# A change to a kernel

A Trainium2 kernel in Tile. Each change is traced through the code before it is run; then its result is given, and at the end why.

## The inputs

From the reference program:

~~~python
kernel_name = 'mk_cond_resid_d2_seqx_r4_6b83bc'
~~~

The reference program's inputs, by name, type and shape:

~~~text
x: float32 [16, 256, 256]
cond_8: float32 [16, 8]
L0_cond_W_up: float32 [8, 512, 256]
L0_cond_b_up: float32 [8, 512]
L0_cond_W_gate: float32 [8, 512, 256]
L0_cond_b_gate: float32 [8, 512]
L0_cond_W_down: float32 [8, 256, 512]
L0_cond_b_down: float32 [8, 256]
L1_cond_skill_gate: float32 [8, 256, 1024]
L1_cond_skill_up: float32 [8, 256, 1024]
L1_cond_skill_down: float32 [8, 1024, 256]
L1_cond_shared_gate: float32 [256, 1024]
L1_cond_shared_up: float32 [256, 1024]
L1_cond_shared_down: float32 [1024, 256]
~~~

## The kernel

This version passes the check below.

~~~python
from contextlib import ExitStack
import concourse.bass as bass
import concourse.tile as tile
from concourse import mybir
from concourse._compat import with_exitstack
F32 = mybir.dt.float32
I32 = mybir.dt.int32
AF = mybir.ActivationFunctionType
ALU = mybir.AluOpType
AX = mybir.AxisListType
FLT_MAX = 3.4028234663852886e38
B, S, D, E = 16, 256, 256, 8
H0, H1 = 512, 1024
P = 128
KD = D // P
K0 = H0 // P
KP = H1 // P // 2
NPR = B // 2
NA = 2 * B
NP2 = (NA - E) // 2
N2 = 2 * S
W0 = KD * H0
OG = W0 + 2 * K0 + KD
F0 = OG + W0
SCALE = 1.0 / 12
SPINS = 6
STEPS = (
    ("X", "A11", "B11"),
    ("Y", "A12", "B21"),
    ("X", "S2", "T2"),
    ("Q", "S1", "nT1"),
    ("X", "nS3", "nT3"),
    ("Y", "A22", "nT4"),
    ("Q", "nS4", "B22"),
)
OPENS = (True, True, False, True, False, True, False)
A_AT = {"A11": 0, "A12": 1, "A21": 2, "A22": 3}
S_AT = {"S1": 0, "S2": 1, "nS3": 2, "nS4": 3}
C11, C21, C12, C22 = range(4)
B_AT = {"B11": 0, "B21": 1, "T2": 2, "B22": 3, "nT1": 4, "nT3": 5, "nT4": 6}
UP, SINGLE_UP = 2, 8
@with_exitstack
def kernel_body(
    ctx: ExitStack,
    tc: tile.TileContext,
    x: bass.AP,
    cond: bass.AP,
    w0: bass.AP,
    w0d: bass.AP,
    wq: bass.AP,
    wd: bass.AP,
    out: bass.AP,
):
    nc = tc.nc
    SP, POOL = mybir.EngineType.SP, mybir.EngineType.Pool
    ctx.enter_context(tc.manual_schedule())
    const = ctx.enter_context(tc.tile_pool(name="const", bufs=1))
    wp = ctx.enter_context(tc.tile_pool(name="wp", bufs=2))
    work = ctx.enter_context(tc.tile_pool(name="work", bufs=2))
    dram = ctx.enter_context(tc.tile_pool(name="dram", bufs=1, space=bass.MemoryType.DRAM))
    ps = ctx.enter_context(tc.tile_pool(name="ps", bufs=2, space=bass.MemoryType.PSUM))
    x1d = dram.tile([B, P, KD, S], F32, name="x1d")
    def bank(tag, name):
        return ps.tile([P, N2], F32, tag=tag, name=name, bufs=1 if tag in "AB" else 2)
    def square(name):
        return work.tile([P, NA, NA], F32, tag="bt", name=name, bufs=7)
    lg = const.tile([P, B, E], F32, name="lg")
    nc.sync.dma_start(lg.rearrange("p b e -> p (b e)"), cond.partition_broadcast(P))
    def x_load(pr):
        t = work.tile([P, KD, N2], F32, tag="x0", name=f"x_{pr}", bufs=3)
        nc.sync.dma_start(t, x[pr])
        return t
    xs = {0: x_load(0)}
    idle = work.tile([P, N2], F32, tag="cp", name="idle", bufs=6)
    nc.vector.memset(idle, 1.0)
    spin = bank("Y", "spin")
    for _ in range(SPINS):
        nc.tensor.matmul(spin, lhsT=idle[:, :P], rhs=idle, start=True, stop=True)
    em8 = const.tile([P, E], F32, name="em8")
    for e in range(E):
        nc.vector.memset(em8[:, e : e + 1], float(e - E))
    em8b = em8.unsqueeze(1).to_broadcast([P, B, E])
    num = const.tile([P, NA], F32, name="num")
    for i in range(NA):
        nc.gpsimd.memset(num[:, i : i + 1], float(i))
    def over_experts(t):
        return t.unsqueeze(2).to_broadcast([P, B, E])
    ats = const.tile([P, NA], F32, name="ats")
    idx1 = const.tile([P, B], I32, name="idx1")
    def as_index(dst, src, shift, most):
        nc.vector.tensor_scalar(dst, src, float(shift), float(most), ALU.add, ALU.min)
    def first_largest(t, k):
        m = const.tile([P, B], F32, name=f"m_{k}")
        nc.vector.tensor_reduce(m, t, AX.X, ALU.max)
        cand = const.tile([P, B, E], F32, name=f"cand_{k}")
        nc.vector.tensor_tensor(cand, t, over_experts(m), ALU.is_equal)
        nc.vector.tensor_tensor(cand, cand, em8b, ALU.mult)
        at = ats[:, bass.ts(k, B)]
        nc.vector.tensor_reduce(at, cand, AX.X, ALU.min)
        return m, at
    m1, at1 = first_largest(lg, 0)
    as_index(idx1, at1, E, E - 1)
    exs_i = const.tile([P, NA], I32, name="exs_i")
    bs_i = const.tile([P, NA], I32, name="bs_i")
    wsort = const.tile([P, NA], F32, name="wsort")
    nwsort = const.tile([P, NA], F32, name="nwsort")
    def choices():
        hot = [const.tile([P, B, E], F32, name=f"hot_{k}") for k in range(2)]
        nc.vector.tensor_tensor(hot[0], em8b, over_experts(at1), ALU.is_equal)
        lg2 = const.tile([P, B, E], F32, name="lg2")
        nc.vector.tensor_scalar(lg2, hot[0], -2.0, 1.0, ALU.mult, ALU.add)
        nc.vector.scalar_tensor_tensor(lg2, lg2, FLT_MAX, lg, ALU.mult, ALU.min)
        _, at2 = first_largest(lg2, 1)
        nc.vector.tensor_tensor(hot[1], em8b, over_experts(at2), ALU.is_equal)
        nc.vector.tensor_scalar(ats, ats, float(-E), -1.0, ALU.max, ALU.min)
        rw = const.tile([P, B, E], F32, name="rw")
        nc.vector.tensor_tensor(rw, lg, over_experts(m1), ALU.subtract)
        nc.scalar.activation(rw, rw, AF.Exp)
        tot = const.tile([P, B], F32, name="tot")
        nc.vector.tensor_reduce(tot, rw, AX.X, ALU.add)
        nc.vector.reciprocal(tot, tot)
        nc.vector.tensor_tensor(rw, rw, over_experts(tot), ALU.mult)
        wts = const.tile([P, 2, B], F32, name="wts")
        for k in range(2):
            nc.vector.tensor_tensor(hot[k], rw, hot[k], ALU.mult)
            nc.vector.tensor_reduce(wts[:, k, :], hot[k], AX.X, ALU.add)
        den = const.tile([P, B], F32, name="den")
        nc.vector.tensor_tensor(den, wts[:, 0, :], wts[:, 1, :], ALU.add)
        nc.vector.reciprocal(den, den)
        wsc = const.tile([P, 2, B], F32, name="wsc")
        for k in range(2):
            nc.vector.tensor_tensor(wts[:, k, :], wts[:, k, :], den, ALU.mult)
        nc.vector.tensor_scalar(wsc, wts, SCALE, None, ALU.mult)
        nc.vector.scalar_tensor_tensor(wts, wts, 1.0 - SCALE, wsc, ALU.mult, ALU.add)
        return wts.rearrange("p k b -> p (k b)")
    def rows_of(t):
        return t.unsqueeze(2).to_broadcast([P, NA, NA])
    def cols_of(t):
        return t.unsqueeze(1).to_broadcast([P, NA, NA])
    def small(name):
        return const.tile([P, NA], F32, name=name)
    def order_of_work(wts):
        tt, red = nc.vector.tensor_tensor, nc.vector.tensor_reduce
        ab = square("ab")
        rank, count, base, left, pos, t = map(small, ("rank", "count", "base", "left", "pos", "t"))
        paired = small("paired")
        tt(ab, rows_of(ats), cols_of(ats), ALU.is_equal)
        yield
        red(count, ab, AX.X, ALU.add)
        yield
        low = square("low")
        tt(low, rows_of(num), cols_of(num), ALU.is_gt)
        yield
        tt(ab, ab, low, ALU.mult)
        yield
        red(rank, ab, AX.X, ALU.add)
        yield
        ci = const.tile([P, NA], I32, name="ci")
        nc.vector.tensor_copy(ci, count)
        nc.vector.tensor_single_scalar(ci, ci, -2, ALU.bitwise_and)
        nc.vector.tensor_copy(count, ci)
        tt(paired, rank, count, ALU.is_lt)
        yield
        tt(ab, rows_of(ats), cols_of(ats), ALU.is_gt)
        yield
        tt(ab, ab, cols_of(paired), ALU.mult)
        yield
        red(base, ab, AX.X, ALU.add)
        yield
        tt(base, base, rank, ALU.add)
        nc.vector.tensor_scalar(left, paired, -1.0, 1.0, ALU.mult, ALU.add)
        tt(low, low, cols_of(left), ALU.mult)
        yield
        red(t, low, AX.X, ALU.add)
        yield
        n_paired = const.tile([P, 1], F32, name="n_paired")
        red(n_paired, paired, AX.X, ALU.add)
        yield
        nc.vector.tensor_scalar(t, t, n_paired, None, ALU.add)
        tt(base, base, t, ALU.subtract)
        tt(base, base, paired, ALU.mult)
        yield
        tt(pos, base, t, ALU.add)
        at = square("at")
        tt(at, rows_of(num), cols_of(pos), ALU.is_equal)
        yield
        def sorted_(dst, v):
            got = square("got")
            tt(got, at, v, ALU.mult)
            red(dst, got, AX.X, ALU.add)
        sorted_(t, cols_of(ats))
        yield
        as_index(exs_i, t, E, E - 1)
        nb = num[:, :B].unsqueeze(1).unsqueeze(1).to_broadcast([P, NA, 2, B])
        got = square("got")
        tt(got.rearrange("p s (k b) -> p s k b", k=2), at.rearrange("p s (k b) -> p s k b", k=2), nb, ALU.mult)
        yield
        red(t, got, AX.X, ALU.add)
        yield
        as_index(bs_i, t, 0, B - 1)
        sorted_(wsort, cols_of(wts))
        yield
        nc.vector.tensor_scalar(nwsort, wsort, -1.0, None, ALU.mult)
    def held(t, i, most, engine=SP):
        return nc.values_load(
            t[0:1, i : i + 1],
            engines=[engine],
            min_val=0,
            max_val=most,
            skip_runtime_bounds_check_because="held between 0 and the largest index when it is made",
        )
    def l0_load(b):
        e = held(idx1, b, E - 1)
        src = w0[bass.ds(e, 1)].rearrange("e p f -> (e p) f")
        w = wp.tile([P, OG], F32, tag="q", name=f"w0u_{b}", bufs=6), wp.tile(
            [P, W0], F32, tag="s", name=f"w0g_{b}", bufs=5
        )
        nc.sync.dma_start(w[0], src[:, :OG])
        nc.sync.dma_start(w[1], src[:, OG:])
        wdn = wp.tile([P, W0], F32, tag="ds" if b % 2 else "d", name=f"w0d_{b}")
        nc.sync.dma_start(wdn, w0d[bass.ds(e, 1)].rearrange("e p f -> (e p) f"))
        return w, wdn
    def l0_up(b, w):
        pr, cols = b // 2, bass.ts(b % 2, S)
        wup = w[0][:, :W0].rearrange("p (c h) -> p c h", c=KD)
        wgt = w[1].rearrange("p (c h) -> p c h", c=KD)
        bu = w[0][:, W0 : W0 + K0]
        bg = w[0][:, W0 + K0 : W0 + 2 * K0]
        hid = work.tile([P, K0, S], F32, tag="bt", name=f"hid_{b}", bufs=7)
        for hh in range(K0 // 2):
            pu = bank("X", f"pu_{b}_{hh}").rearrange("p (j s) -> p j s", j=2)
            pg = bank("Q", f"pg_{b}_{hh}").rearrange("p (j s) -> p j s", j=2)
            for dst, wt in ((pu, wup), (pg, wgt)):
                for j in range(2):
                    for c in range(KD):
                        nc.tensor.matmul(
                            dst[:, j, :],
                            lhsT=wt[:, c, bass.ts(2 * hh + j, P)],
                            rhs=xs[pr][:, c, cols],
                            start=(c == 0),
                            stop=(c == KD - 1),
                        )
            for _ in range(2):
                next(order, None)
            sil = work.tile([P, 2, S], F32, tag="cp", name=f"sil_{b}_{hh}", bufs=6)
            for j in range(2):
                h = 2 * hh + j
                nc.scalar.activation(
                    sil[:, j, :], pu[:, j, :], AF.Silu, bias=bu[:, h : h + 1]
                )
                nc.vector.scalar_tensor_tensor(
                    hid[:, h, :], pg[:, j, :], bg[:, h : h + 1], sil[:, j, :],
                    ALU.add, ALU.mult,
                )
        return hid
    def l0_down(b, w, wdn, hid):
        pr, cols = b // 2, bass.ts(b % 2, S)
        wdn = wdn.rearrange("p (c d) -> p c d", c=K0)
        bd = w[0][:, W0 + 2 * K0 :]
        for c in range(KD):
            po = bank("AB"[c], f"po0_{b}_{c}")
            for h in range(K0):
                nc.tensor.matmul(
                    po[:, :S],
                    lhsT=wdn[:, h, bass.ts(c, P)],
                    rhs=hid[:, h, :],
                    start=(h == 0),
                    stop=(h == K0 - 1),
                )
            xv = xs[pr][:, c, cols]
            nc.vector.scalar_tensor_tensor(
                xv, po[:, :S], bd[:, c : c + 1], xv, ALU.add, ALU.add
            )
        nc.gpsimd.dma_start(x1d[b], xs[pr][:, :, cols])
        nc.gpsimd.dma_start(out[b], xs[pr][:, :, cols])
    class Unit:
        def __init__(self, n, experts=None, batches=None, at=None):
            self.n, self.at = n, at
            self.fixed_expert, self.fixed_batches = experts, batches
            self.width = 1 if at is not None and at >= 2 * NP2 else 2
            self.q, self.s = {}, {}
        def expert(self):
            if self.fixed_expert is not None:
                return self.fixed_expert
            if not hasattr(self, "e"):
                self.e = held(exs_i, self.at, E - 1)
            return self.e
        def batch(self, t, engine=SP):
            if self.fixed_batches is not None:
                return self.fixed_batches[t]
            return held(bs_i, self.at + t, B - 1, engine)
        def weight(self, t, sign=1):
            if self.at is None:
                return None
            v = wsort if sign > 0 else nwsort
            return v[:, self.at + t : self.at + t + 1]
        def load_q(self, j):
            t = wp.tile([P, 2, 4, P], F32, tag="q", name=f"q_{self.n}_{j}", bufs=6)
            src = wq[bass.ds(self.expert(), 1), j].rearrange("e p f -> (e p) f")
            nc.sync.dma_start(t.rearrange("p m k h -> p (m k h)"), src)
            self.q[j] = t
        def load_d(self):
            t = wp.tile([P, 4, KP, P], F32, tag="d", name=f"d_{self.n}")
            src = wd[bass.ds(self.expert(), 1)].rearrange("e p f -> (e p) f")
            nc.sync.dma_start(t.rearrange("p k j h -> p (k j h)"), src)
            self.d = t
        def load_x(self):
            t = work.tile([P, 7, S], F32, tag="xt", name=f"xt_{self.n}")
            for i in range(self.width):
                src = x1d[bass.ds(self.batch(i), 1)].rearrange("b p c s -> (b p) c s")
                nc.sync.dma_start(t[:, 2 * i : 2 * i + 2, :], src)
            self.xt = t
        def sums_x(self):
            if self.width == 2:
                self.sums_b(self.xt)
                self.x = {n: self.xt[:, i, :] for n, i in B_AT.items()}
        @staticmethod
        def sums_b(t):
            tt = nc.vector.tensor_tensor
            tt(t[:, 4:6, :], t[:, 0:3:2, :], t[:, 2:4, :], ALU.subtract)
            tt(t[:, 2, :], t[:, C22, :], t[:, 4, :], ALU.add)
            tt(t[:, 6, :], t[:, C21, :], t[:, 2, :], ALU.subtract)
        @staticmethod
        def sums_a(a, s):
            tt = nc.gpsimd.tensor_tensor
            tt(s("S1"), a("A21"), a("A22"), ALU.add)
            tt(s("S2"), s("S1"), a("A11"), ALU.subtract)
            tt(s("nS3"), a("A21"), a("A11"), ALU.subtract)
            tt(s("nS4"), s("S2"), a("A12"), ALU.subtract)
        def sums_q(self, j):
            if self.width == 2:
                s = wp.tile([P, 2, 4, P], F32, tag="s", name=f"s_{self.n}_{j}", bufs=5)
                q = self.q[j]
                self.sums_a(lambda n: q[:, :, A_AT[n], :], lambda n: s[:, :, S_AT[n], :])
                self.s[j] = s
        def sums_d(self):
            if self.width == 2:
                s = wp.tile([P, 4, KP, P], F32, tag="ds", name=f"ds_{self.n}")
                d = self.d
                self.sums_a(lambda n: d[:, A_AT[n]], lambda n: s[:, S_AT[n]])
                self.ds = s
        def add_out(self, ys):
            first = None
            for t in range(self.width):
                dst = out[bass.ds(self.batch(t, POOL), 1)].rearrange("b p c s -> (b p) c s")
                ins = nc.gpsimd.dma_start(dst, ys[:, :, t, :], accum_op=ALU.add)
                first = first or ins
    class Pair(Unit):
        def start(self):
            self.banks, self.copies, self.c, self.acts = {}, {}, {}, []
        def copy(self, j, n):
            t = work.tile([P, N2], F32, tag="cp", name=f"{n}_{self.n}_{j}", bufs=6)
            nc.scalar.activation(t, self.banks["X", j], AF.Copy)
            self.copies[n, j] = t
        def combine(self, j, block, n, tag, op):
            nc.vector.tensor_tensor(
                self.c[j][:, block].rearrange("p m s -> p (m s)"),
                self.copies[n, j], self.banks[tag, j], op,
            )
        def up(self, j, k):
            tag, a, b = STEPS[k]
            if k == 0:
                self.c[j] = work.tile([P, 4, 2, S], F32, tag="c", name=f"c_{self.n}_{j}")
            if OPENS[k]:
                self.banks[tag, j] = bank(tag, f"{tag}_{self.n}_{j}_{k}")
            for m in range(2):
                nc.tensor.matmul(
                    self.banks[tag, j][:, bass.ts(m, S)],
                    lhsT=self.q[j][:, m, A_AT[a], :] if a in A_AT else self.s[j][:, m, S_AT[a], :],
                    rhs=self.x[b],
                    start=OPENS[k] and m == 0,
                    stop=True,
                    skip_group_check=True,
                )
            if k == 0:
                self.copy(j, "u1")
            elif k == 1:
                self.combine(j, C11, "u1", "Y", ALU.add)
            elif k == 2:
                self.copy(j, "u2")
            elif k == 4:
                self.copy(j, "u3")
                self.combine(j, C22, "u3", "Q", ALU.subtract)
            elif k == 5:
                self.combine(j, C21, "u3", "Y", ALU.add)
            elif k == 6:
                self.combine(j, C12, "u2", "Q", ALU.subtract)
        def act(self, j):
            c = self.c[j]
            nc.scalar.activation(c[:, :, 0, :], c[:, :, 0, :], AF.Gelu_apprx_tanh)
            t = work.tile([P, 7, S], F32, tag="bt", name=f"bt_{self.n}_{j}", bufs=7)
            nc.vector.tensor_tensor(t[:, 0:4, :], c[:, :, 0, :], c[:, :, 1, :], ALU.mult)
            self.acts.append(t)
        def act_sums(self, j):
            self.sums_b(self.acts[j])
        def down(self, k):
            tag, a, b = STEPS[k]
            if k == 0:
                self.ys = work.tile([P, KD, 2, S], F32, tag="ys", name=f"ys_{self.n}")
            if OPENS[k]:
                self.banks[tag] = bank({"X": "A", "Q": "B", "Y": "Y"}[tag], f"d{tag}_{self.n}_{k}")
            src = self.d[:, A_AT[a]] if a in A_AT else self.ds[:, S_AT[a]]
            d = self.banks[tag][:, :S]
            for j in range(KP):
                nc.tensor.matmul(
                    d,
                    lhsT=src[:, j, :],
                    rhs=self.acts[j][:, B_AT[b], :],
                    start=OPENS[k] and j == 0,
                    stop=j == KP - 1,
                    skip_group_check=True,
                )
            def early(block):
                t = work.tile([P, S], F32, tag="dz", name=f"dz_{self.n}_{block}", bufs=4)
                w = self.weight(block // 2)
                nc.scalar.activation(t, self.banks["X"][:, :S], AF.Copy, scale=1.0 if w is None else w)
                self.copies[block] = t
            def late(block, tag, sign):
                t, src = self.copies[block], self.banks[tag][:, :S]
                dst = self.ys[:, block % 2, block // 2, :]
                w = self.weight(block // 2, sign)
                if w is None:
                    nc.vector.tensor_tensor(dst, t, src, ALU.add if sign > 0 else ALU.subtract)
                else:
                    nc.vector.scalar_tensor_tensor(dst, src, w, t, ALU.mult, ALU.add)
            if k == 0:
                early(C11)
            elif k == 1:
                late(C11, "Y", 1)
            elif k == 2:
                early(C12)
            elif k == 4:
                early(C22)
                early(C21)
                late(C22, "Q", -1)
            elif k == 5:
                late(C21, "Y", 1)
            elif k == 6:
                late(C12, "Q", -1)
                self.add_out(self.ys)
        def run(self, line):
            self.start()
            for j in range(KP):
                line.quarter()
                line.main(UP, lambda j=j: self.up(j, 0))
                line.main(UP, lambda j=j: self.up(j, 1))
                for k in (2, 3, 4, 5):
                    line.main(UP, lambda j=j, k=k: self.up(j, k))
                line.later(2 * UP, lambda j=j: self.up(j, 6))
                line.later(3 * UP, lambda j=j: self.act(j))
                line.later(6 * UP, lambda j=j: self.act_sums(j))
            for k in range(7):
                line.later(18 + 6 * k, lambda k=k: self.down(k))
            line.later(18 + 6 * 7, lambda: None)
    class Single(Unit):
        def up(self, j):
            pg, pu = bank("X", f"pg_{self.n}_{j}"), bank("Q", f"pu_{self.n}_{j}")
            for m, dst in enumerate((pg, pu)):
                for half in range(2):
                    for c in range(KD):
                        nc.tensor.matmul(
                            dst[:, bass.ts(half, S)],
                            lhsT=self.q[j][:, m, 2 * half + c, :],
                            rhs=self.xt[:, c, :],
                            start=(c == 0),
                            stop=(c == KD - 1),
                        )
            gel = work.tile([P, N2], F32, tag="cp", name=f"gel_{self.n}_{j}", bufs=6)
            act = work.tile([P, N2], F32, tag="cp", name=f"act_{self.n}_{j}", bufs=6)
            nc.scalar.activation(gel, pg, AF.Gelu_apprx_tanh)
            nc.vector.tensor_tensor(act, gel, pu, ALU.mult)
            self.acts.append(act)
        def down(self, j):
            if j == 0:
                self.po = bank("Y", f"po_{self.n}")
            for half in range(2):
                for c in range(KD):
                    nc.tensor.matmul(
                        self.po[:, bass.ts(c, S)],
                        lhsT=self.d[:, 2 * c + half, j, :],
                        rhs=self.acts[j][:, bass.ts(half, S)],
                        start=(j == 0 and half == 0 and c == 0),
                        stop=(j == KP - 1 and half == 1),
                        skip_group_check=True,
                    )
            if j == KP - 1:
                ys = work.tile([P, KD, 1, S], F32, tag="ys", name=f"ys_{self.n}")
                nc.scalar.activation(
                    ys.rearrange("p c t s -> p (c t s)"), self.po, AF.Copy, scale=self.weight(0)
                )
                self.add_out(ys)
        def run(self, line):
            self.acts = []
            for j in range(KP):
                line.quarter()
                line.main(SINGLE_UP, lambda j=j: self.up(j))
                line.later(SINGLE_UP, lambda j=j: self.down(j))
            line.later(SINGLE_UP, lambda: None)
    units = [Pair(0, E, (0, 1))]
    units += [Pair(1 + i, at=2 * i) for i in range(NP2)]
    units += [Single(1 + NP2 + i, at=2 * NP2 + i) for i in range(NA - 2 * NP2)]
    units += [Pair(len(units) + i, E, (2 * i, 2 * i + 1)) for i in range(1, NPR)]
    quarters = [(u, j) for u in units for j in range(KP)]
    Q_AHEAD, S_AHEAD = 5, 3
    class Line:
        def __init__(self):
            self.clock, self.waiting, self.at = 0, [], -1
        def main(self, time, f):
            f()
            self.clock += time
            self.flush(self.clock)
        def later(self, after, f):
            self.waiting.append((self.clock + after, len(self.waiting), f))
        def flush(self, until):
            while True:
                due = [w for w in self.waiting if w[0] <= until]
                if not due:
                    return
                first = min(due, key=lambda w: w[0])
                self.waiting.remove(first)
                first[2]()
        def quarter(self):
            self.at += 1
            n, j = divmod(self.at, KP)
            if self.at + Q_AHEAD < len(quarters):
                u, i = quarters[self.at + Q_AHEAD]
                u.load_q(i)
            if self.at + S_AHEAD < len(quarters):
                u, i = quarters[self.at + S_AHEAD]
                u.sums_q(i)
            if n + 1 < len(units):
                if j == 1:
                    units[n + 1].load_x()
                if j == 3:
                    units[n + 1].sums_x()
            if j == 0 and n:
                units[n].load_d()
            if j == 2:
                units[n].sums_d()
    loaded, summed = [], []
    def load_ahead():
        u, j = quarters[len(loaded)]
        u.load_q(j)
        loaded.append(j)
    def sum_ahead():
        u, j = quarters[len(summed)]
        u.sums_q(j)
        summed.append(j)
    pending, order = None, iter(())
    for b in range(B):
        w, wdn = l0_load(b)
        if b % 2 == 0 and b // 2 + 1 < NPR:
            xs[b // 2 + 1] = x_load(b // 2 + 1)
        hid = l0_up(b, w)
        if pending is not None:
            l0_down(*pending)
        pending = (b, w, wdn, hid)
        if b == 0:
            order = order_of_work(choices())
        if b >= B - Q_AHEAD + 2:
            load_ahead()
        if b == B - 1:
            units[0].load_x()
            units[0].sums_x()
        if b >= B - S_AHEAD + 1:
            sum_ahead()
    l0_down(*pending)
    while len(loaded) < Q_AHEAD:
        load_ahead()
    while len(summed) < S_AHEAD:
        sum_ahead()
    units[0].load_d()
    line = Line()
    for u in units:
        u.run(line)
    line.flush(1 << 30)
def kernel(**inputs):
    import numpy as np
    import concourse.bacc as bacc
    from concourse.bass_utils import run_bass_kernel_spmd
    a = {k: np.asarray(v) for k, v in inputs.items()}
    def rows(w):
        *lead, r, f = w.shape
        w = w.reshape(*lead, r // P, P, f)
        w = np.swapaxes(w, -3, -2)
        return np.ascontiguousarray(w).reshape(*lead, P, (r // P) * f)
    def bias(v):
        return rows(v[..., None])
    def with_shared(w, s):
        return np.concatenate([a[w], a[s][None]], axis=0)
    w0 = np.concatenate(
        [
            rows(np.swapaxes(a["L0_cond_W_up"], 1, 2)),
            bias(a["L0_cond_b_up"]),
            bias(a["L0_cond_b_gate"]),
            bias(a["L0_cond_b_down"]),
            rows(np.swapaxes(a["L0_cond_W_gate"], 1, 2)),
        ],
        axis=-1,
    )
    wq = np.stack(
        [
            with_shared("L1_cond_skill_gate", "L1_cond_shared_gate"),
            with_shared("L1_cond_skill_up", "L1_cond_shared_up"),
        ]
    ).reshape(2, E + 1, KD, P, 2, KP, P)
    wq = wq.transpose(1, 5, 3, 0, 4, 2, 6).reshape(E + 1, KP, P, 2 * 4 * P)
    wd = with_shared("L1_cond_skill_down", "L1_cond_shared_down").reshape(E + 1, 2, KP, P, KD, P)
    wd = wd.transpose(0, 3, 4, 1, 2, 5).reshape(E + 1, P, 4 * KP * P)
    x = a["x"].reshape(NPR, N2, KD, P).transpose(0, 3, 2, 1)
    arrays = {
        "x_dram": x,
        "cond_dram": a["cond_8"].reshape(1, B * E),
        "w0_dram": w0,
        "w0d_dram": rows(np.swapaxes(a["L0_cond_W_down"], 1, 2)),
        "wq_dram": wq,
        "wd_dram": wd,
    }
    arrays = {k: np.ascontiguousarray(v) for k, v in arrays.items()}
    nc = bacc.Bacc("TRN2", target_bir_lowering=False, num_devices=1)
    args = [
        nc.dram_tensor(k, v.shape, mybir.dt.from_np(v.dtype), kind="ExternalInput").ap()
        for k, v in arrays.items()
    ]
    args.append(nc.dram_tensor("out_dram", (B, P, KD, S), F32, kind="ExternalOutput").ap())
    with tile.TileContext(nc) as tc:
        kernel_body(tc, *args)
    r = run_bass_kernel_spmd(nc, [arrays], core_ids=[0])
    y = r.results[0]["out_dram"]
    return np.ascontiguousarray(y.transpose(0, 3, 2, 1)).reshape(B, S, D)
~~~

## The check

Each version is built for the chip and then run in the instruction-level simulator with its race detector on. The run must end, and the outputs must be finite and agree with the reference within bounds. A version can fail by a data race, a semaphore race, a deadlock, NaN or inf, wrong values, a read of memory that it has not written, or a refusal by the build. The simulator fills memory that was never written with NaN and refuses most reads of bytes that still belong to an earlier tile. Tile gives a tile its slot at its first write; tiles of one tag take their slots in the order in which the code first writes them, while other ready work may be reordered; a deadlock over slots is found when the kernel is built.

## Change 1, to the kernel above

~~~diff
--- before.py
+++ after.py
@@ -20,10 +20,11 @@
 NP2 = (NA - E) // 2
 N2 = 2 * S
 W0 = KD * H0
+WH = W0 // 2
 OG = W0 + 2 * K0 + KD
 F0 = OG + W0
 SCALE = 1.0 / 12
-SPINS = 6
+SPINS = 5
 STEPS = (
     ("X", "A11", "B11"),
     ("Y", "A12", "B21"),
@@ -64,13 +65,15 @@
         return ps.tile([P, N2], F32, tag=tag, name=name, bufs=1 if tag in "AB" else 2)
     def square(name):
         return work.tile([P, NA, NA], F32, tag="bt", name=name, bufs=7)
+    lg0 = const.tile([1, 1, E], F32, name="lg0")
+    nc.sync.dma_start(lg0.rearrange("p b e -> p (b e)"), cond[:, :E])
     lg = const.tile([P, B, E], F32, name="lg")
-    nc.sync.dma_start(lg.rearrange("p b e -> p (b e)"), cond.partition_broadcast(P))
     def x_load(pr):
         t = work.tile([P, KD, N2], F32, tag="x0", name=f"x_{pr}", bufs=3)
         nc.sync.dma_start(t, x[pr])
         return t
     xs = {0: x_load(0)}
+    nc.sync.dma_start(lg.rearrange("p b e -> p (b e)"), cond.partition_broadcast(P))
     idle = work.tile([P, N2], F32, tag="cp", name="idle", bufs=6)
     nc.vector.memset(idle, 1.0)
     spin = bank("Y", "spin")
@@ -81,25 +84,32 @@
         nc.vector.memset(em8[:, e : e + 1], float(e - E))
     em8b = em8.unsqueeze(1).to_broadcast([P, B, E])
     num = const.tile([P, NA], F32, name="num")
-    for i in range(NA):
-        nc.gpsimd.memset(num[:, i : i + 1], float(i))
     def over_experts(t):
         return t.unsqueeze(2).to_broadcast([P, B, E])
     ats = const.tile([P, NA], F32, name="ats")
     idx1 = const.tile([P, B], I32, name="idx1")
     def as_index(dst, src, shift, most):
         nc.vector.tensor_scalar(dst, src, float(shift), float(most), ALU.add, ALU.min)
-    def first_largest(t, k):
-        m = const.tile([P, B], F32, name=f"m_{k}")
+    def first_largest(t, k, at):
+        n, b = t.shape[0], t.shape[1]
+        m = const.tile([n, b], F32, name=f"m_{k}")
         nc.vector.tensor_reduce(m, t, AX.X, ALU.max)
-        cand = const.tile([P, B, E], F32, name=f"cand_{k}")
-        nc.vector.tensor_tensor(cand, t, over_experts(m), ALU.is_equal)
-        nc.vector.tensor_tensor(cand, cand, em8b, ALU.mult)
-        at = ats[:, bass.ts(k, B)]
+        cand = const.tile([n, b, E], F32, name=f"cand_{k}")
+        nc.vector.tensor_tensor(cand, t, m.unsqueeze(2).to_broadcast([n, b, E]), ALU.is_equal)
+        nc.vector.tensor_tensor(
+            cand, cand, em8[:n].unsqueeze(1).to_broadcast([n, b, E]), ALU.mult
+        )
         nc.vector.tensor_reduce(at, cand, AX.X, ALU.min)
-        return m, at
-    m1, at1 = first_largest(lg, 0)
+        return m
+    at0 = const.tile([1, 1], F32, name="at0")
+    idx0 = const.tile([1, 1], I32, name="idx0")
+    first_largest(lg0, 0, at0)
+    as_index(idx0, at0, E, E - 1)
+    at1 = ats[:, :B]
+    m1 = first_largest(lg, 1, at1)
     as_index(idx1, at1, E, E - 1)
+    for i in range(NA):
+        nc.gpsimd.memset(num[:, i : i + 1], float(i))
     exs_i = const.tile([P, NA], I32, name="exs_i")
     bs_i = const.tile([P, NA], I32, name="bs_i")
     wsort = const.tile([P, NA], F32, name="wsort")
@@ -110,7 +120,8 @@
         lg2 = const.tile([P, B, E], F32, name="lg2")
         nc.vector.tensor_scalar(lg2, hot[0], -2.0, 1.0, ALU.mult, ALU.add)
         nc.vector.scalar_tensor_tensor(lg2, lg2, FLT_MAX, lg, ALU.mult, ALU.min)
-        _, at2 = first_largest(lg2, 1)
+        at2 = ats[:, B:]
+        first_largest(lg2, 2, at2)
         nc.vector.tensor_tensor(hot[1], em8b, over_experts(at2), ALU.is_equal)
         nc.vector.tensor_scalar(ats, ats, float(-E), -1.0, ALU.max, ALU.min)
         rw = const.tile([P, B, E], F32, name="rw")
@@ -210,32 +221,40 @@
             skip_runtime_bounds_check_because="held between 0 and the largest index when it is made",
         )
     def l0_load(b):
-        e = held(idx1, b, E - 1)
+        e = held(idx1, b, E - 1) if b else held(idx0, 0, E - 1)
         src = w0[bass.ds(e, 1)].rearrange("e p f -> (e p) f")
         w = wp.tile([P, OG], F32, tag="q", name=f"w0u_{b}", bufs=6), wp.tile(
             [P, W0], F32, tag="s", name=f"w0g_{b}", bufs=5
         )
-        nc.sync.dma_start(w[0], src[:, :OG])
-        nc.sync.dma_start(w[1], src[:, OG:])
+        if b == 0:
+            for lo, hi in ((0, WH), (WH, OG)):
+                nc.sync.dma_start(w[0][:, lo:hi], src[:, lo:hi])
+                nc.sync.dma_start(w[1][:, lo : lo + WH], src[:, OG + lo : OG + lo + WH])
+        else:
+            nc.sync.dma_start(w[0], src[:, :OG])
+            nc.sync.dma_start(w[1], src[:, OG:])
         wdn = wp.tile([P, W0], F32, tag="ds" if b % 2 else "d", name=f"w0d_{b}")
         nc.sync.dma_start(wdn, w0d[bass.ds(e, 1)].rearrange("e p f -> (e p) f"))
         return w, wdn
-    def l0_up(b, w):
-        pr, cols = b // 2, bass.ts(b % 2, S)
-        wup = w[0][:, :W0].rearrange("p (c h) -> p c h", c=KD)
-        wgt = w[1].rearrange("p (c h) -> p c h", c=KD)
-        bu = w[0][:, W0 : W0 + K0]
-        bg = w[0][:, W0 + K0 : W0 + 2 * K0]
-        hid = work.tile([P, K0, S], F32, tag="bt", name=f"hid_{b}", bufs=7)
-        for hh in range(K0 // 2):
+    class First:
+        def __init__(self, b):
+            self.b = b
+            self.w, self.wdn = l0_load(b)
+            self.hid = work.tile([P, K0, S], F32, tag="bt", name=f"hid_{b}", bufs=7)
+        def up(self, hh):
+            b, w = self.b, self.w
+            pr, cols = b // 2, bass.ts(b % 2, S)
+            bu = w[0][:, W0 : W0 + K0]
+            bg = w[0][:, W0 + K0 : W0 + 2 * K0]
             pu = bank("X", f"pu_{b}_{hh}").rearrange("p (j s) -> p j s", j=2)
             pg = bank("Q", f"pg_{b}_{hh}").rearrange("p (j s) -> p j s", j=2)
-            for dst, wt in ((pu, wup), (pg, wgt)):
+            for dst, wt in ((pu, w[0]), (pg, w[1])):
+                wt = wt[:, bass.ts(hh, WH)].rearrange("p (c h) -> p c h", c=KD)
                 for j in range(2):
                     for c in range(KD):
                         nc.tensor.matmul(
                             dst[:, j, :],
-                            lhsT=wt[:, c, bass.ts(2 * hh + j, P)],
+                            lhsT=wt[:, c, bass.ts(j, P)],
                             rhs=xs[pr][:, c, cols],
                             start=(c == 0),
                             stop=(c == KD - 1),
@@ -249,30 +268,30 @@
                     sil[:, j, :], pu[:, j, :], AF.Silu, bias=bu[:, h : h + 1]
                 )
                 nc.vector.scalar_tensor_tensor(
-                    hid[:, h, :], pg[:, j, :], bg[:, h : h + 1], sil[:, j, :],
+                    self.hid[:, h, :], pg[:, j, :], bg[:, h : h + 1], sil[:, j, :],
                     ALU.add, ALU.mult,
                 )
-        return hid
-    def l0_down(b, w, wdn, hid):
-        pr, cols = b // 2, bass.ts(b % 2, S)
-        wdn = wdn.rearrange("p (c d) -> p c d", c=K0)
-        bd = w[0][:, W0 + 2 * K0 :]
-        for c in range(KD):
-            po = bank("AB"[c], f"po0_{b}_{c}")
-            for h in range(K0):
-                nc.tensor.matmul(
-                    po[:, :S],
-                    lhsT=wdn[:, h, bass.ts(c, P)],
-                    rhs=hid[:, h, :],
-                    start=(h == 0),
-                    stop=(h == K0 - 1),
+        def down(self):
+            b = self.b
+            pr, cols = b // 2, bass.ts(b % 2, S)
+            wdn = self.wdn.rearrange("p (c d) -> p c d", c=K0)
+            bd = self.w[0][:, W0 + 2 * K0 :]
+            for c in range(KD):
+                po = bank("AB"[c], f"po0_{b}_{c}")
+                for h in range(K0):
+                    nc.tensor.matmul(
+                        po[:, :S],
+                        lhsT=wdn[:, h, bass.ts(c, P)],
+                        rhs=self.hid[:, h, :],
+                        start=(h == 0),
+                        stop=(h == K0 - 1),
+                    )
+                xv = xs[pr][:, c, cols]
+                nc.vector.scalar_tensor_tensor(
+                    xv, po[:, :S], bd[:, c : c + 1], xv, ALU.add, ALU.add
                 )
-            xv = xs[pr][:, c, cols]
-            nc.vector.scalar_tensor_tensor(
-                xv, po[:, :S], bd[:, c : c + 1], xv, ALU.add, ALU.add
-            )
-        nc.gpsimd.dma_start(x1d[b], xs[pr][:, :, cols])
-        nc.gpsimd.dma_start(out[b], xs[pr][:, :, cols])
+            nc.gpsimd.dma_start(x1d[b], xs[pr][:, :, cols])
+            nc.gpsimd.dma_start(out[b], xs[pr][:, :, cols])
     class Unit:
         def __init__(self, n, experts=None, batches=None, at=None):
             self.n, self.at = n, at
@@ -305,7 +324,10 @@
             nc.sync.dma_start(t.rearrange("p k j h -> p (k j h)"), src)
             self.d = t
         def load_x(self):
-            t = work.tile([P, 7, S], F32, tag="xt", name=f"xt_{self.n}")
+            if self.width == 2:
+                t = work.tile([P, 7, S], F32, tag="xt", name=f"xt_{self.n}")
+            else:
+                t = work.tile([P, KD, S], F32, tag="x0", name=f"xt_{self.n}", bufs=3)
             for i in range(self.width):
                 src = x1d[bass.ds(self.batch(i), 1)].rearrange("b p c s -> (b p) c s")
                 nc.sync.dma_start(t[:, 2 * i : 2 * i + 2, :], src)
@@ -340,12 +362,15 @@
                 self.sums_a(lambda n: d[:, A_AT[n]], lambda n: s[:, S_AT[n]])
                 self.ds = s
         def add_out(self, ys):
-            first = None
             for t in range(self.width):
                 dst = out[bass.ds(self.batch(t, POOL), 1)].rearrange("b p c s -> (b p) c s")
-                ins = nc.gpsimd.dma_start(dst, ys[:, :, t, :], accum_op=ALU.add)
-                first = first or ins
+                nc.gpsimd.dma_start(dst, ys[:, :, t, :], accum_op=ALU.add)
     class Pair(Unit):
+        last = False
+        def load_z(self):
+            self.z = work.tile([P, KD, 2, S], F32, tag="x0", name="z", bufs=3)
+            for t in range(2):
+                nc.sync.dma_start(self.z[:, :, t, :], out[self.batch(t)])
         def start(self):
             self.banks, self.copies, self.c, self.acts = {}, {}, {}, []
         def copy(self, j, n):
@@ -412,9 +437,13 @@
                 )
             def early(block):
                 t = work.tile([P, S], F32, tag="dz", name=f"dz_{self.n}_{block}", bufs=4)
+                self.copies[block] = t
+                if self.last:
+                    z = self.z[:, block % 2, block // 2, :]
+                    nc.vector.tensor_tensor(t, z, self.banks["X"][:, :S], ALU.add)
+                    return
                 w = self.weight(block // 2)
                 nc.scalar.activation(t, self.banks["X"][:, :S], AF.Copy, scale=1.0 if w is None else w)
-                self.copies[block] = t
             def late(block, tag, sign):
                 t, src = self.copies[block], self.banks[tag][:, :S]
                 dst = self.ys[:, block % 2, block // 2, :]
@@ -423,6 +452,8 @@
                     nc.vector.tensor_tensor(dst, t, src, ALU.add if sign > 0 else ALU.subtract)
                 else:
                     nc.vector.scalar_tensor_tensor(dst, src, w, t, ALU.mult, ALU.add)
+                if self.last:
+                    nc.sync.dma_start(out[self.batch(block // 2)][:, block % 2, :], dst)
             if k == 0:
                 early(C11)
             elif k == 1:
@@ -437,20 +468,23 @@
                 late(C21, "Y", 1)
             elif k == 6:
                 late(C12, "Q", -1)
-                self.add_out(self.ys)
-        def run(self, line):
+                if not self.last:
+                    self.add_out(self.ys)
+        def run(self, line, among=()):
             self.start()
+            among = list(among)
             for j in range(KP):
-                line.quarter()
-                line.main(UP, lambda j=j: self.up(j, 0))
-                line.main(UP, lambda j=j: self.up(j, 1))
-                for k in (2, 3, 4, 5):
+                line.quarter(self, j)
+                for k in range(6):
                     line.main(UP, lambda j=j, k=k: self.up(j, k))
                 line.later(2 * UP, lambda j=j: self.up(j, 6))
                 line.later(3 * UP, lambda j=j: self.act(j))
                 line.later(6 * UP, lambda j=j: self.act_sums(j))
+                if among:
+                    among.pop(0)()
+            step = 7 if self is units[-2] else 6
             for k in range(7):
-                line.later(18 + 6 * k, lambda k=k: self.down(k))
+                line.later(18 + step * k, lambda k=k: self.down(k))
             line.later(18 + 6 * 7, lambda: None)
     class Single(Unit):
         def up(self, j):
@@ -472,7 +506,7 @@
             self.acts.append(act)
         def down(self, j):
             if j == 0:
-                self.po = bank("Y", f"po_{self.n}")
+                self.po = bank("A" if self is lone else "Y", f"po_{self.n}")
             for half in range(2):
                 for c in range(KD):
                     nc.tensor.matmul(
@@ -489,18 +523,30 @@
                     ys.rearrange("p c t s -> p (c t s)"), self.po, AF.Copy, scale=self.weight(0)
                 )
                 self.add_out(ys)
+        def piece(self, line, j):
+            if j == 0:
+                self.acts = []
+            line.quarter(self, j)
+            line.main(0 if self is lone else SINGLE_UP, lambda: self.up(j))
+            line.later(SINGLE_UP, lambda: self.down(j))
         def run(self, line):
-            self.acts = []
             for j in range(KP):
-                line.quarter()
-                line.main(SINGLE_UP, lambda j=j: self.up(j))
-                line.later(SINGLE_UP, lambda j=j: self.down(j))
-            line.later(SINGLE_UP, lambda: None)
-    units = [Pair(0, E, (0, 1))]
-    units += [Pair(1 + i, at=2 * i) for i in range(NP2)]
-    units += [Single(1 + NP2 + i, at=2 * NP2 + i) for i in range(NA - 2 * NP2)]
-    units += [Pair(len(units) + i, E, (2 * i, 2 * i + 1)) for i in range(1, NPR)]
-    quarters = [(u, j) for u in units for j in range(KP)]
+                self.piece(line, j)
+    NS = NA - 2 * NP2
+    NF = 2
+    units = [Pair(i, E, (2 * i, 2 * i + 1)) for i in range(NF)]
+    units += [Pair(NF + i, at=2 * i) for i in range(NP2)]
+    units += [Single(NF + NP2 + i, at=2 * NP2 + i) for i in range(NS)]
+    units += [Pair(NP2 + NS + i, E, (2 * i, 2 * i + 1)) for i in range(NF, NPR)]
+    lone = units[NF + NP2 + NS - 1]
+    quarters = []
+    for u in units:
+        if u is not lone:
+            for j in range(KP):
+                quarters.append((u, j))
+                if u.n == lone.n + 1:
+                    quarters.append((lone, j))
+    units[-1].last = True
     Q_AHEAD, S_AHEAD = 5, 3
     class Line:
         def __init__(self):
@@ -519,24 +565,28 @@
                 first = min(due, key=lambda w: w[0])
                 self.waiting.remove(first)
                 first[2]()
-        def quarter(self):
+        def quarter(self, unit, j):
             self.at += 1
-            n, j = divmod(self.at, KP)
-            if self.at + Q_AHEAD < len(quarters):
-                u, i = quarters[self.at + Q_AHEAD]
+            assert quarters[self.at] == (unit, j)
+            def ahead(n):
+                return quarters[self.at + n] if self.at + n < len(quarters) else (None, 0)
+            u, i = ahead(Q_AHEAD)
+            if u:
                 u.load_q(i)
-            if self.at + S_AHEAD < len(quarters):
-                u, i = quarters[self.at + S_AHEAD]
+            u, i = ahead(S_AHEAD)
+            if u:
                 u.sums_q(i)
-            if n + 1 < len(units):
-                if j == 1:
-                    units[n + 1].load_x()
-                if j == 3:
-                    units[n + 1].sums_x()
-            if j == 0 and n:
-                units[n].load_d()
+                if i == 0:
+                    u.load_x()
+            u, i = ahead(1)
+            if u and i == 0:
+                u.sums_x()
+            if j == 0 and unit.n:
+                unit.load_d()
             if j == 2:
-                units[n].sums_d()
+                unit.sums_d()
+            if unit is units[-1] and j == 1:
+                unit.load_z()
     loaded, summed = [], []
     def load_ahead():
         u, j = quarters[len(loaded)]
@@ -546,33 +596,46 @@
         u, j = quarters[len(summed)]
         u.sums_q(j)
         summed.append(j)
-    pending, order = None, iter(())
+    firsts, order = [], iter(())
     for b in range(B):
-        w, wdn = l0_load(b)
+        firsts.append(First(b))
         if b % 2 == 0 and b // 2 + 1 < NPR:
             xs[b // 2 + 1] = x_load(b // 2 + 1)
-        hid = l0_up(b, w)
-        if pending is not None:
-            l0_down(*pending)
-        pending = (b, w, wdn, hid)
+        if b >= B - Q_AHEAD + 1:
+            load_ahead()
+        if b >= B - S_AHEAD:
+            sum_ahead()
+        if b < B - 2:
+            firsts[b].up(0)
+            firsts[b].up(1)
+            if b:
+                firsts[b - 1].down()
         if b == 0:
             order = order_of_work(choices())
-        if b >= B - Q_AHEAD + 2:
-            load_ahead()
-        if b == B - 1:
+        if b == B - 4:
             units[0].load_x()
+        if b == B - 3:
             units[0].sums_x()
-        if b >= B - S_AHEAD + 1:
-            sum_ahead()
-    l0_down(*pending)
     while len(loaded) < Q_AHEAD:
         load_ahead()
     while len(summed) < S_AHEAD:
         sum_ahead()
     units[0].load_d()
     line = Line()
+    def left_over(up, down):
+        if up is not None:
+            for hh in range(2):
+                firsts[up].up(hh)
+        if down is not None:
+            firsts[down].down()
+    pieces = [(B - 2, B - 3), (B - 1, None), (None, B - 2), (None, B - 1)]
     for u in units:
-        u.run(line)
+        if u is units[0]:
+            u.run(line, [lambda p=p: left_over(*p) for p in pieces])
+        elif u.n == lone.n + 1:
+            u.run(line, [lambda j=j: lone.piece(line, j) for j in range(KP)])
+        elif u is not lone:
+            u.run(line)
     line.flush(1 << 30)
 def kernel(**inputs):
     import numpy as np
@@ -588,13 +651,16 @@
         return rows(v[..., None])
     def with_shared(w, s):
         return np.concatenate([a[w], a[s][None]], axis=0)
+    def halves(w):
+        w = rows(np.swapaxes(w, 1, 2)).reshape(E, P, KD, 2, H0 // 2)
+        return w.transpose(0, 1, 3, 2, 4).reshape(E, P, W0)
     w0 = np.concatenate(
         [
-            rows(np.swapaxes(a["L0_cond_W_up"], 1, 2)),
+            halves(a["L0_cond_W_up"]),
             bias(a["L0_cond_b_up"]),
             bias(a["L0_cond_b_gate"]),
             bias(a["L0_cond_b_down"]),
-            rows(np.swapaxes(a["L0_cond_W_gate"], 1, 2)),
+            halves(a["L0_cond_W_gate"]),
         ],
         axis=-1,
     )
~~~

### Trace

**Step 1. Hunks.**
- Constants: `WH = 512`, `SPINS = 5`.
- Routing: new `lg0 [1,1,8]`; the `lg` DMA moves after x_0.
- `first_largest(t,k,at)` takes its shapes from t. New `at0`, `idx0`. The num memsets move later.
- `l0_load`: batch 0 uses `idx0` and four partial DMAs.
- `First` replaces l0_up/l0_down; weights are read by halves.
- Single `load_x` moves to tag x0; `load_z` also uses x0.
- Last pair: z is added in `early`, and `late` stores on SP.
- `step` is 7 for units[-2]. The lone Single uses bank A and runs between quarters of the next pair.
- Unit order, `quarter` and the layer 0/1 seam change. Host `halves` is new.

**Step 2. Routing.** `cond[:, :E]` is [1,8], matching `lg0`. `em8` is memset before `first_largest(lg0,...)`, so `em8[:1]` is written. Names m_0, m_1, m_2 are distinct. `at0 - E` semantics are as before: at0 + 8 capped at 7 gives 0..7. `at2 = ats[:, B:]` is 16 wide, matching lg2. `num` is first read in `order_of_work`, which runs from b=1, after its memsets in code.

**Step 3. Weight layout.** Does the half order match? `halves` makes [half][c][256]. Device: `wt[:, bass.ts(hh, WH)]` takes 512 floats as (c=2, h=256), then `bass.ts(j, P)`, which is hidden block 2hh+j. Bias columns at W0=1024 are unmoved. Batch 0 pieces: w[0] 0:512 and 512:1034; w[1] 0:512 and 512:1024 from OG and OG+512. Every byte is covered.

**Step 4. Quarter order.** NF=2, NP2=12, NS=8: units 0-1 shared, 2-13 pairs, 14-21 singles, 22-27 shared. lone=21. The list has (22,0),(21,0),(22,1),(21,1)...; `run(line, [lone.piece...])` calls the quarters in that order, so the assert holds. Loads: unit 1's x at (0,1), sums at (0,3); unit 23's x at (21,2), sums at (21,3). Units 0 and 1 have fixed experts and batches.

**Step 5. Seam, tag q (6).** After b=15's load the live tiles are w13, q0, q1, w14, q2, w15, six exactly, with w12 freed by down(12) at b=13. q3 waits for q0, last read by up(0,5) in quarter 0. That PE work needs xt_0 and q0, both ahead of q3 on SP, and s0, which Pool sums from q0. q4 takes w13 after piece 0, whose up(14) weights were also ahead. q5 takes q1 in quarter 1; q6 takes q2 or w14 in quarter 2; xt_1 lies behind q6 and is needed only by the sums before unit 1. No cycle.

**Step 6. Seam, tags s (5), d, ds, bt.** s: g14, s0, s1, g15, s2 make five; s3 waits for g14, read by piece 0, and needs q3, which waits only for quarter 0. s4 takes s0, released by up(0,6) in quarter 1. d: w12 is gone before d_0; w14 goes at piece 2, before d_1. ds: w13 goes at piece 0, before ds_0 in quarter 2; w15 at piece 3, before ds_1. bt: hid 14, hid 15 and the first acts stay within 7.

**Step 7. Bank Q at the seam.** Q_0_0 lives until up(0,6), in quarter 1. Piece 0 opens pg_14_0 and pg_14_1. Would pg_14_1 be forced onto Q_0_0's bank? Under strict rotation it would, and PE would stall for ever. Tile's stated rule is allocation from a free pool, so pg_14_1 takes pg_14_0's bank once VectorE has read it. This closes only by that rule. X has no such holder.

**Step 8. Lone unit.** Let unit 23 start at T. d_23 is requested with d_22 and d_21 live. down(21,3) comes at T+8, after up(23,0..3), whose inputs were loaded earlier; the free slot then serves d_23. d_22's last read, down(22,5), is at T+48, just before d_24. Bank A: po_21 opens at T-28 and is evacuated at T+8; dX_22 opens at T+18. Q: Q_22_j plus pu_21_j is two, and up(j,6) comes before the next Q at k=3. cp: u2, u1/u3, gel and act fit in six.

**Step 9. Step 7 for unit 26.** Unit 27 starts at T. act(27,3) at T+54 comes before down(26,6) at T+60, so its bt tile is the eighth. VectorE waits there. Does down(26,6) need later vector work? It accumulates into B, whose read `late(C22,...)` came at k=4, and late C21 was emitted at T+53. PE gets through and the slot frees. act_sums(27,3) at T+60 was queued later than down(26,6), so the tie falls the right way. down(27,0) is at T+66.

**Step 10. xt and x0.** Unit n+2's xt is loaded at quarter (n+1,1); up(n,3,6) ran in (n+1,0). x_7 is free after piece 3, long before the single tiles. A single writes planes 0:2 of [P,2,S] and reads c=0,1. First dynamic x1d read is unit 2's, at (1,1), after x1d[15] is issued in piece 3.

**Step 11. z and the final stores.** All routed adds end with lone, emitted in unit 23. `load_z` comes at (27,1), reading out[14], out[15] on SP after Pool accumulates with runtime addresses. A DMA that reads what an earlier DMA wrote is unordered without a completion wait, so this needs Tile's dependency on `out`; the accumulates over earlier plain writes needed the same kind of edge, though only within Pool. `early` computes z+X, a legal single PSUM input; `late` adds or subtracts once. The SP stores follow z's arrival, since each value depends on z. z indices block%2, block//2 match ys. Each of four blocks is stored once.

**Step 12. Space.** Work and weight tags total 195968 B and are unchanged; constants grow from about 6 KB by under 200 B, against about 208 KiB. It fits by over 10 KB.

**Step 13. Weighing.** No certain fault appears. The remaining risks are the free-slot choice in steps 7 and 8, which would mean a build deadlock, and the cross-queue edge on `out`. The riskiest new access is `nc.sync.dma_start(self.z[:, :, t, :], out[self.batch(t)])`, closed by its place after every routed `add_out` with Tile's tracking. The forecast is a pass.

Verdict before the run: it passes the check (chance of passing: 82 in 100).

### Result

The version passed the check. It also gave the right result on a Trainium2 chip.

## Why change 1 passed

A near version deadlocked:

~~~text
DeadlockException: Deadlock detected!
Tile d_14_4331 (needed by I-4332, InstDMACopy from kernel.py::324) is waiting for a slot of tag 'd' of pool 'wp' (bufs=2); all of that tag's slots are held by d_12_3986, d_13_4202.
Tile dQ_12_3_4347 (needed by I-4348, InstMatmult from kernel.py::430) is waiting for a slot of tag 'B' of pool 'ps' (bufs=1); all of that tag's slots are held by po_13_4261.
If the tiles on a line above must be live at the same time, raise bufs= for their tag or give some of them another tag.
  line 688, in kernel: with tile.TileContext(nc) as tc:
~~~

From that version to this one:

~~~diff
--- before.py
+++ after.py
@@ -483,6 +483,7 @@
                 if among:
                     among.pop(0)()
+            step = 7 if self is units[-2] else 6
             for k in range(7):
-                line.later(18 + 6 * k, lambda k=k: self.down(k))
+                line.later(18 + step * k, lambda k=k: self.down(k))
             line.later(18 + 6 * 7, lambda: None)
     class Single(Unit):
@@ -506,5 +507,5 @@
         def down(self, j):
             if j == 0:
-                self.po = bank("AB"[self.n % 2], f"po_{self.n}")
+                self.po = bank("A" if self is lone else "Y", f"po_{self.n}")
             for half in range(2):
                 for c in range(KD):
@@ -527,5 +528,5 @@
                 self.acts = []
             line.quarter(self, j)
-            line.main(SINGLE_UP, lambda: self.up(j))
+            line.main(0 if self is lone else SINGLE_UP, lambda: self.up(j))
             line.later(SINGLE_UP, lambda: self.down(j))
         def run(self, line):
@@ -533,9 +534,10 @@
                 self.piece(line, j)
     NS = NA - 2 * NP2
-    units = [Pair(0, E, (0, 1))]
-    units += [Pair(1 + i, at=2 * i) for i in range(NP2)]
-    units += [Single(1 + NP2 + i, at=2 * NP2 + i) for i in range(NS)]
-    units += [Pair(len(units) - 1 + i, E, (2 * i, 2 * i + 1)) for i in range(1, NPR)]
-    lone = units[NP2 + NS]
+    NF = 2
+    units = [Pair(i, E, (2 * i, 2 * i + 1)) for i in range(NF)]
+    units += [Pair(NF + i, at=2 * i) for i in range(NP2)]
+    units += [Single(NF + NP2 + i, at=2 * NP2 + i) for i in range(NS)]
+    units += [Pair(NP2 + NS + i, E, (2 * i, 2 * i + 1)) for i in range(NF, NPR)]
+    lone = units[NF + NP2 + NS - 1]
     quarters = []
     for u in units:
@@ -622,8 +624,10 @@
     line = Line()
     def left_over(up, down):
-        line.main(SINGLE_UP, lambda: firsts[up // 2].up(up % 2))
+        if up is not None:
+            for hh in range(2):
+                firsts[up].up(hh)
         if down is not None:
-            line.main(SINGLE_UP, firsts[down].down)
-    pieces = [(2 * B - 4, B - 3), (2 * B - 3, None), (2 * B - 2, B - 2), (2 * B - 1, B - 1)]
+            firsts[down].down()
+    pieces = [(B - 2, B - 3), (B - 1, None), (None, B - 2), (None, B - 1)]
     for u in units:
         if u is units[0]:
~~~

The easiest place to break is the change from the last routed pair to the first Single. Let T be the clock when that Single starts. Its `down(0)` is due at T+16 and `down(3)` at T+40. The pair before it runs `down(k)` at T+18+6k, so it opens A at T+18 and B at T+36, both inside the Single's life.

The near version chose `bank("AB"[self.n % 2], ...)`, which gives unit 13 the only B slot. At T+36 `dQ_12_3` needs B, but `po_13` is freed only after the T+40 matmuls, which stand later in TensorE's order. The message names exactly that pair. `d_14` waiting on `d_12` and `d_13` is likely the consequence, since both are still to be read by the blocked matmuls.

Now `bank("A" if self is lone else "Y", ...)` puts ordinary Singles on Y, which has two slots. The pair's Y banks open at T+24 and T+48, and the first is read by `late(C11, "Y", 1)`, so two slots suffice.

The lone Single may use A: with T the start of unit 23, it holds A from T-28 to T+8, and unit 22 opens A at T+18.

The rule is one live tile per slot under fixed TensorE order; it comes from the code and the message.

The trace in hindsight. The forecast was right. Step 8 did the deciding kind of work: po_21 at T-28, evacuated at T+8, dX_22 at T+18, all confirmed on recount. It covers only the lone unit. No step placed an ordinary Single's `po` against the downs of the pair before it, which is where the near version deadlocked, so the reasons are incomplete. Step 7 rested on the free-pool rule; the pass settles that `pg_14_1` gets a slot while Q_0_0 is live. Step 9's eight `bt` tiles over seven slots and its T+60 tie also recount correctly and are settled. Step 11's order between the Pool accumulates and the SP read of `out` leaned on Tile's tracking; the race check passed. Step 12's 195968 bytes recounts with padding.

To carry over. When a software-pipelined schedule changes a PSUM tile's tag, lay the first and last use of that tile on the clock beside the delayed work of the unit before it, at every change of unit kind. Under fixed TensorE order, a tag with one slot must not be opened by the new unit before the old unit's pending opening of it unless the new unit also finishes first.
